# A change to a kernel

A Trainium2 kernel in raw Bass. Each change is traced through the code before it is run; then its result is given, and at the end why.

## The inputs

The reference program's inputs, by name, type and shape:

~~~text
x: float32 [8, 128, 512]
itok_B_9_3973: int32 [8]
condB_codebook: float32 [8]
L0_cond_conv_w: float32 [1, 1, 5]
L0_ffn_w_gate: float32 [1376, 512]
L0_ffn_w_up: float32 [1376, 512]
L0_ffn_w_down: float32 [512, 1376]
L1_cond_weight: float32 [512, 512]
L1_cond_scale_log: float32 [512, 4, 1]
L1_cond_lora_A: float32 [64, 512]
L1_cond_lora_B: float32 [512, 64]
L1_ffn_W_base: float32 [512, 512]
L1_ffn_b_base: float32 [512]
L1_ffn_lora_A: float32 [16, 8, 512]
L1_ffn_lora_B: float32 [16, 512, 8]
L1_ffn_router_W: float32 [16, 512]
L1_ffn_router_b: float32 [16]
L1_ffn_domain_prior: float32 [16]
L1_ffn_active: int32 [4]
~~~

## The kernel

This version passes the check below. Parts that the changes do not touch are left out, as marked.

~~~python
from contextlib import ExitStack
import concourse.bass as bass
from concourse import mybir
F32 = mybir.dt.float32
F32R = mybir.dt.float32r
BF16 = mybir.dt.bfloat16
I16 = mybir.dt.int16
I32 = mybir.dt.int32
ALU = mybir.AluOpType
ACT = mybir.ActivationFunctionType
AX = mybir.AxisListType
P = 128
NB, E, H = 8, 128, 512
F = 1376
KH = H // P
KF = -(-F // P)
FL = F - (KF - 1) * P
HT_EARLY = 8
HT_LATE = KF - HT_EARLY
CHUNKS = [(0, 464), (464, 464), (928, 448)]
NC = len(CHUNKS)
NCB = 8
NT = NCB - 1
GROUP = 128
RANK0 = 64
LORA0_FACTOR = 32.0 / RANK0
COPIES = P // RANK0
DELTA_FACTOR = LORA0_FACTOR / COPIES
NE, NACT, RK = 16, 4, 8
ZC = NACT * RK
ZL = ZC + NACT
ZS = 3 * ZC + 2
SEL_END = KH * ZL + 2 * NACT
TAPS = 5
SMALL = NCB + NB + NACT
NW = float(F * H)
QMAX = 127.0
EPS = 1e-5
WARM_HEAD = 7
HALF = TAPS // 2
HEAD = 2 * H + SMALL + KH * KH
GROUPS = [(0, 2), (2, 5), (5, NB)]
X_BY_DMA = 3
H_BY_DMA = 7
KW = KF - 1
TINY_SQUARE = 1e-36
STAND_IN = 1e-15
T_ORDER = (3, 1, 5, 0, 2, 4, 6)
SLOTS = 16
DOWN_PARTS = [(0, 3, P), (3, 3, P), (6, 2, P), (8, 2, P), (KF - 1, 1, FL)]
RESULTS = [(b, 0, H) for b in range(NB - 1)] + [(NB - 1, 0, H // 2), (NB - 1, H // 2, H)]
DOWN_BY_ACT = (1, 3)
SUMMED_BY_ACT = 3
def build(nc, x, head, lora0, w_gate_t, w_up_t, w_down_t, cond_w, w_base_t, b_base,
          lora1, router, conv_band, out):
    with ExitStack() as ctx:
        def sb(name, shape, dt=F32):
            return ctx.enter_context(nc.sbuf_tensor(name, shape, dt))
        def sem(name):
            return ctx.enter_context(nc.semaphore(name))
        bank = [ctx.enter_context(nc.psum_tensor(f"bank{i}", [P, 512], F32)) for i in range(8)]
        bank_hT = [bank[0][:].bitcast(BF16), bank[1][:].bitcast(BF16)]
        bank_hTi = [bank[0][:].bitcast(I16), bank[1][:].bitcast(I16)]
        bank_down = bank[2]
        late = slice(HT_LATE * P, HT_LATE * P + H)
        bank_xT = [bank[6][:].bitcast(BF16)[:, 0:H]] + [bank_hT[1][:, late]] * (NB - 1)
        bank_xTi = [bank[6][:].bitcast(I16)[:, 0:H]] + [bank_hTi[1][:, late]] * (NB - 1)
        bank_x1T = bank[3]
        bank_zt = [bank[2], bank[1]]
        bank_zr = bank[3]
        bank_zs = [bank[3], bank[1]]
        bank_m = [bank[0], bank[1], bank[2], bank[3]]
        bank_ms = bank[3][:, SEL_END:SEL_END + KH * ZL]
        bank_delta = [bank[2], bank[3], bank[6], bank[7]]
        bank_cb = [bank[4], bank[5], bank[4], bank[5]]
        bank_sel = bank[3]
        bank_b = bank[2]
        conv0 = (HT_LATE * P + H) // 2
        bank_conv = [bank[6][:, 512 - NB:512], bank[4][:, 512 - NB:512], bank[1][:, conv0:conv0 + NB]]
        bank_total = [bank[7][:, 0:KH], bank[7][:, 0:KH], bank[2][:, 0:len(DOWN_PARTS)]]
        bank_warm = bank[4]
        bank_g = [bank[4], bank[6]]
        bank_u = [bank[5], bank[7]]
        bank_y = [bank[i] for i in (4, 5, 6, 7, 2, 0, 4, 5, 6)]
        xs = sb("xs", [P, NB, H])
        raw = [sb("raw_gate", [P, KH * F]), sb("raw_up", [P, KH * F])]
# ... lines 87 to 129 left out
        with nc.sbuf_tensor("masks", [P, SLOTS, H], F32R) as mask_sb:
            pass
        with nc.sbuf_tensor("raw_down", [P, SLOTS, H], F32) as raw_down:
# ... lines 133 to 162 left out
        arow = sb("arow", [P, NB])
        qx = sb("qx", [P, NB])
        s_g = sb("s_g", [P, NB])
        s_u = sb("s_u", [P, NB])
# ... lines 167 to 170 left out
        w127 = sb("w127", [P, 3])
# ... lines 172 to 233 left out
        delta_done = sem("delta_done")
# ... lines 235 to 242 left out
        mask_done = sem("mask_done")
        mask_used = sem("mask_used")
        cb_ps = sem("cb_ps")
        value_done = sem("value_done")
        weff_done = sem("weff_done")
        qx_done = sem("qx_done")
        len_done = sem("len_done")
        below_done = sem("below_done")
        masked_done = sem("masked_done")
        xsum_done = sem("xsum_done")
        ymean_done = sem("ymean_done")
        conv_ps = sem("conv_ps")
        ycond_done = sem("ycond_done")
# ... lines 256 to 260 left out
        wtot_ps = sem("wtot_ps")
        wtot_read = sem("wtot_read")
        winv_done = sem("winv_done")
        tern_int = sem("tern_int")
        tern_out = sem("tern_out")
# ... lines 266 to 274 left out
        xt_ps = sem("xt_ps")
        xt_landed = [sem("xt_landed_even"), sem("xt_landed_odd")]
        ht_landed = sem("ht_landed")
        xt_done = sem("xt_done")
# ... lines 279 to 303 left out
        def chunk_no(b, c):
            return NC * b + c
        def xt_landings(b):
            return sum(1 for i in range(X_BY_DMA, b + 1) if i % 2 == b % 2)
        def ht_copies(b):
            return 2 * min(b + 1, H_BY_DMA) + 3 * max(0, b + 1 - H_BY_DMA)
# ... lines 310 to 316 left out
            def load_x(b):
                sp.dma_start(xs[:, b, :], x[b]).then_inc(ld_x[b], 16)
            def load_gate(k):
                sp.dma_start(raw_gate[:, k, :], gate_v[:, k, :]).then_inc(ld_gate[k], 16)
            def load_up(k):
                sp.dma_start(raw_up[:, k, :], up_v[:, k, :]).then_inc(ld_up[k], 16)
            def load_wbase(k):
                sp.dma_start(wbt[:, k, :], wbase_v[:, k, :]).then_inc(ld_wbase[k], 16)
# ... lines 325 to 353 left out
            def transpose_x(b):
                sp.wait_ge(xq_pool_done, b - 1)
                if b - 2 >= X_BY_DMA:
                    sp.wait_ge(xt_done, b - 1)
                sp.dma_start(xt_i[:, b % 2, :, :], xq_bits[:, b % 2, :].bitcast(I16), transpose=True)\
                    .then_inc(xt_landed[b % 2], 16)
            def transpose_h(b):
                sp.wait_ge(hint_done, b + 1)
                if b >= 1:
                    sp.wait_ge(ht_done, ht_copies(b - 1))
                sp.dma_start(ht_i, h_i[:, b % 2, :], transpose=True).then_inc(ht_landed, 16)
# ... lines 365 to 380 left out
            def scaled_weight(k):
                pool.wait_ge(inv_done, 1)
                pool.wait_ge(ld_cond[k], 16)
                v = cond[:, k, :].rearrange("p (g i) -> p g i", g=KH)
                pool.tensor_tensor(v, v, scl_inv[:, k, :].unsqueeze(2).broadcast_to([P, KH, GROUP]),
                                   ALU.mult).then_inc(condn_done, 1)
            def w_eff(k):
                pool.wait_ge(delta_done, min(k + 2, KH))
                pool.wait_ge(value_done, k + 1)
                pool.tensor_tensor(cond[:, k, :], cond[:, k, :], delta[:, k, :], ALU.add).then_inc(weff_done, 1)
            def masked_x(b):
                m = masked[:, b - GROUPS[2][0], :]
                pool.wait_ge(ld_x[b], 16)
                pool.wait_ge(len_done, 1)
                pool.tensor_scalar(m, t_iota[:], len_f[:, b:b + 1], None, ALU.is_lt).then_inc(below_done, 1)
                pool.wait_ge(below_done, b - GROUPS[2][0] + 1)
                pool.tensor_tensor(m, m, xs[:, b, :], ALU.mult).then_inc(masked_done, 1)
# ... lines 398 to 418 left out
            def x_quantise(b):
                pool.wait_ge(qx_done, 2 if b < GROUPS[2][0] else 3)
                if b - 2 < X_BY_DMA:
                    pool.wait_ge(xt_ps, b - 1)
                else:
                    pool.wait_ge(xt_landed[b % 2], 16 * xt_landings(b - 2))
                pool.tensor_scalar(xq_i[:, b % 2, :], xs[:, b, :], gate[:, b:b + 1], qx[:, b:b + 1],
                                   ALU.mult, ALU.mult).then_inc(xq_pool_done, 1)
            def residual_scale(b):
                pool.wait_ge(hscale_done, b + 1)
                pool.tensor_scalar(s_d[:, b:b + 1], harow[:, b:b + 1], w127[:, 2:3], None, ALU.mult).then_inc(sd_done, 1)
# ... lines 430 to 437 left out
        def _(act):
# ... lines 439 to 449 left out
            def diagonals(i):
                act.activation(diag_h[:, i, :], ident[:], ACT.Copy,
                               scale=step_h[:, i:i + 1].bitcast(F32)).then_inc(diag_done, 1)
                act.activation(diag_l[:, i, :], ident[:], ACT.Copy, scale=step_l[:, i:i + 1]).then_inc(diag_done, 1)
            def delta_out(k):
                act.wait_ge(*((norm_done, k + 1) if k < KH - 1 else (delta_ps, KH)))
                act.activation(delta[:, k, :], bank_delta[k][:], ACT.Copy,
                               scale=DELTA_FACTOR).then_inc(delta_done, 1)
            act.wait_ge(ident_done, 2)
            act.wait_ge(step_done, 1)
# ... lines 460 to 462 left out
            def weight_sum(i, k, src, rows=P):
                n = src.shape[1] * (src.shape[2] if len(src.shape) > 2 else 1)
                dst = junk_a[0:rows, 0:n]
                if k > 0:
                    act.wait_ge(wsum_done[i], k)
                elif i > 0:
                    act.wait_ge(wsum_done[i - 1], KH)
                if len(src.shape) > 2:
                    dst = dst.rearrange("p (j h) -> p j h", j=src.shape[1])
                act.activation(dst, src, ACT.Abs, accum_out=wsum[0:rows, i, k:k + 1]).then_inc(wsum_done[i], 1)
            for k in range(KH):
# ... lines 474 to 479 left out
                if k == 1:
# ... lines 481 to 483 left out
                    act.activation(pr[:, 0:1], pr[:, 0:1], ACT.Ln, bias=eps12[0:NE, 0:1]).then_inc(lp_done, 1)
                    act.preload_act_table_set("silu_and_others")
            def weight_sum_up(k):
                act.wait_ge(ld_up[k], 16)
                weight_sum(1, k, raw_up[:, k, :])
            def rounded_chunk(i, c):
                n = i * NC + c
                f0, w = CHUNKS[c]
                act.wait_ge(winv_done, i + 1)
                if n >= 2:
                    act.wait_ge(tern_out, n - 1)
                src = (raw_gate, raw_up)[i]
                act.activation(tern_i[:, n % 2, 0:KH * w].rearrange("p (k f) -> p k f", k=KH),
                               src[:, :, f0:f0 + w], ACT.Copy, scale=winv[:, i:i + 1]).then_inc(tern_int, 1)
            def x_evacuate(b):
                if b < X_BY_DMA:
                    act.wait_ge(xt_ps, b + 1)
                    src = bank_xTi[b].rearrange("p (k e) -> p k e", k=KH)
                else:
                    act.wait_ge(xt_landed[b % 2], 16 * xt_landings(b))
                    src = xt_i[:, b % 2, :, :]
                if b >= 2:
                    act.wait_ge(gu_ps, NC * (b - 1))
                act.activation(xq_t[:, b % 2, :, :], src, ACT.Copy).then_inc(xt_done, 1)
            def masked_sum(b):
                i = b - GROUPS[2][0]
                act.wait_ge(masked_done, i + 1)
                act.activation(masked[:, i, :], masked[:, i, :], ACT.Copy,
                               accum_out=ysum[:, b:b + 1]).then_inc(xsum_done, 1)
            def conv_out(g):
                b0, b1 = GROUPS[g]
                act.wait_ge(conv_ps, g + 1)
                act.activation(ycond[:, b0:b1], bank_conv[g][:, 0:b1 - b0], ACT.Copy).then_inc(ycond_done, 1)
            def gate_silu(g):
                b0, b1 = GROUPS[g]
                act.wait_ge(ysafe_done, g + 1)
                act.activation(ysilu[:, b0:b1], ysafe[:, b0:b1], ACT.Silu).then_inc(ysilu_done, 1)
            def m_copy(k):
                act.wait_ge(fold_ps, k + 1)
                if k == 0:
                    act.wait_ge(tern_out, 2 * NC - 1)
                act.activation(m_full[:, k, :], bank_m[k][:], ACT.Copy).then_inc(mfull_done, 1)
            def m_high(k):
                act.wait_ge(mfull_done, k + 1)
                act.activation(m_h[:, k, :], m_full[:, k, :], ACT.Copy).then_inc(mh_done, 1)
            weight_sum_up(0)
            weight_sum_up(1)
            weight_sum_up(2)
            rounded_chunk(0, 0)
            weight_sum_up(3)
            rounded_chunk(0, 1)
            conv_out(0)
            rounded_chunk(0, 2)
            gate_silu(0)
            rounded_chunk(1, 0)
            x_evacuate(0)
            rounded_chunk(1, 1)
            def weight_sum_down(i):
                j0, n, rows = DOWN_PARTS[i]
                act.wait_ge(ld_down[i], 16)
                weight_sum(2, i, raw_down[0:rows, j0:j0 + n, :], rows)
            def rounded_down(i):
                j0, n, rows = DOWN_PARTS[i]
                act.wait_ge(winv_done, 3)
                act.wait_ge(tern_out, 2 * NC + max(i - 1, 0))
                act.activation(tern_i[0:rows, i % 2, 0:n * H].rearrange("p (k f) -> p k f", k=n),
                               raw_down[0:rows, j0:j0 + n, :], ACT.Copy,
                               scale=winv[0:rows, 2:3]).then_inc(tern_int, 1)
            def silu_chunk(b, c):
                n = chunk_no(b, c)
                w = CHUNKS[c][1]
                act.wait_ge(gate_ps, n + 1)
                if n >= 2:
                    act.wait_ge(hmul_done, n - 1)
                act.activation(silu[:, n % 2, 0:w], bank_g[n % 2][:, 0:w], ACT.Silu,
                               scale=s_g[:, b:b + 1]).then_inc(silu_done, 1)
            def hidden_round(b):
                act.wait_ge(hscale_done, b + 1)
                if b >= 2:
                    act.wait_ge(ht_landed, 16 * (b - 1))
                act.activation(h_i[:, b % 2, 0:F], hbuf[b % 2], ACT.Copy,
                               scale=hq[:, b:b + 1]).then_inc(hint_done, 1)
# ... lines 566 to 584 left out
            def x1_high(b):
                act.wait_ge(x1t_ps, b + 1)
                if b == 0:
                    act.wait_ge(tern_out, 2 * NC + len(DOWN_PARTS))
                act.activation(x1t_h[:, b, :, :], bank_x1T[:].rearrange("p (k e) -> p k e", k=KH),
                               ACT.Copy).then_inc(x1h_done, 1)
            for b in range(NB + 3):
                if b < NB and b != 1:
                    silu_chunk(b, 0)
                if b == 0:
                    rounded_chunk(1, 2)
                if b == 2:
                    rounded_down(1)
                if b < NB:
                    silu_chunk(b, 1)
                if b >= 4:
                    x1_high(b - 3)
# ... lines 602 to 612 left out
                if b == NB:
                    hidden_evacuate(b - 1)
                if b == 1:
                    silu_chunk(1, 2)
                if 1 <= b < NB - 1:
                    x_evacuate(b + 1)
                if b == 0:
                    x_evacuate(1)
                if b == 2:
                    rounded_down(3)
                    for i in range(GROUPS[2][0], NB):
                        masked_sum(i)
                if b == 3:
                    gate_silu(2)
# ... lines 627 to 658 left out
        def _(pe):
            def keep_clock(n):
                for i in range(n):
                    pe.matmul(bank_warm[:], warm[:, 0:P], warm[:], start=True, stop=True)
            def lora_delta(k):
                pe.matmul(bank_delta[k][:], lora_bt[:, k * P:(k + 1) * P], lora_a,
                          start=True, stop=True).then_inc(delta_ps, 1)
# ... lines 666 to 670 left out
            def weight_total(i, dst, parts):
                if i < 2:
                    pe.wait_ge(wsum_done[i], parts)
                else:
                    pe.wait_ge(wsum_done[i], SUMMED_BY_ACT)
                    pe.wait_ge(dsum_dve_done, parts - SUMMED_BY_ACT)
                if i == 0:
                    pe.wait_ge(delta_done, KH)
                    pe.wait_ge(iota_done, 5)
                elif i == 1:
                    pe.wait_ge(wtot_read, 1)
                else:
                    pe.wait_ge(mfull_done, 3)
                pe.matmul(dst, ones[:], wsum[:, i, 0:parts], start=True, stop=True).then_inc(wtot_ps, 1)
            def selection(k):
                if k == 0:
                    pe.wait_ge(sel_done, 2)
                    pe.wait_ge(ld_exp, 32)
                    pe.wait_ge(mfull_done, KH)
                if k < KH:
                    pe.matmul(bank_sel[:, k * ZL:k * ZL + ZC], l1a[:, k * P:(k + 1) * P], sel_er[:, 0:ZC],
                              start=True, stop=True)
                    pe.matmul(bank_sel[:, k * ZL + ZC:(k + 1) * ZL], rw[:, k * P:(k + 1) * P], sel_e[:],
                              start=True, stop=True)
                else:
                    for i in range(2):
                        mm = pe.matmul(bank_sel[:, KH * ZL + i * NACT:KH * ZL + (i + 1) * NACT], pr_bc[:, i, :],
                                       sel_e[:], start=True, stop=True)
                    mm.then_inc(sel_ps, 1)
            def codebook(k):
                if k >= 2:
                    pe.wait_ge(value_done, k - 1)
                for n, t in enumerate(T_ORDER):
                    if k == 0:
                        pe.wait_ge(diag_done, 2 * (n + 1))
                    i = NT * k + n
                    pe.wait_ge(mask_done, i + 1)
                    pe.matmul(bank_cb[k][:], diag_h[:, t, :], mask[i % SLOTS], start=(n == 0), stop=False)
                    mm = pe.matmul(bank_cb[k][:], diag_l[:, t, :], mask[i % SLOTS], start=False, stop=(n == NT - 1))
                    if n < NT - 1:
                        mm.then_inc(mask_used, 1)
                mm.then_inc(cb_ps, 1)
            def fold(o, k):
                pe.wait_ge(weff_done, o + 1)
                pe.wait_ge(ld_wbase[o], 16)
                if o == 0:
                    pe.wait_ge(delta_done, 3)
                mm = pe.matmul(bank_m[k][:], cond[:, o, k * P:(k + 1) * P], wbt[:, o, :],
                               start=(o == 0), stop=(o == KH - 1))
                if o == KH - 1:
                    mm.then_inc(fold_ps, 1)
            def b_rows():
                pe.wait_ge(wtot_read, 3)
                pe.wait_ge(sel_done, 2)
                pe.wait_ge(ld_exp, 32)
                pe.matmul(bank_b[0:3 * ZC, :], sel_er[:], l1b, start=True, stop=True).then_inc(b_ps, 1)
            def conv(g):
                pe.wait_ge(ymean_done, g + 1)
                if g == 1:
                    pe.wait_ge(silu_done, 1)
                if g == 0:
                    pe.wait_ge(ld_band, 16)
                    pe.wait_ge(delta_done, KH)
                b0, b1 = GROUPS[g]
                pe.matmul(bank_conv[g][:, 0:b1 - b0], band[:], ymean[:, b0:b1], start=True,
                          stop=True).then_inc(conv_ps, 1)
            def last_fold(k):
                if k == 0:
                    pe.wait_ge(sel_read, 2)
                for o in range(KH):
                    mm = pe.matmul(bank_ms[:, k * ZL:(k + 1) * ZL], cond[:, o, k * P:(k + 1) * P],
                                   sel_f[:, o, :], start=(o == 0), stop=(o == KH - 1))
                if k == KH - 1:
                    mm.then_inc(ms_ps, 1)
            codebook(0)
            lora_delta(2)
            lora_delta(3)
            codebook(1)
            for k in range(KH):
                fold(0, k)
            codebook(2)
            weight_total(0, bank_total[0], KH)
            for k in range(KH):
                fold(1, k)
            codebook(3)
            conv(0)
            weight_total(1, bank_total[1], KH)
            for k in range(KH):
                fold(2, k)
            def x_transposes(b):
                pe.wait_ge(*((xq_done, b + 1) if b < 2 else (xq_pool_done, b - 1)))
                pe.wait_ge(ident_done, 2)
                if b == 0:
                    pe.wait_ge(ycond_done, 1)
                else:
                    pe.wait_ge(xt_done, b)
                if b == 1:
                    pe.wait_ge(mfull_done, 2)
                for k in range(KH):
                    mm = pe.transpose(bank_xT[b][:, k * P:(k + 1) * P], xq_bits[:, b % 2, k * P:(k + 1) * P],
                                      ident_b[:])
                mm.then_inc(xt_ps, 1)
            def last_columns(dst, high, low):
                for k in range(KH):
                    if k < KH - 1:
                        pe.matmul(dst[0:2 * ZL, :], m_s[:, k, :], high(k), start=(k == 0), stop=False)
                    pe.matmul(dst[0:ZL, :], m_s[:, k, 0:ZL], low(k), start=False, stop=False)
                return pe.matmul(dst[0:2 * ZL, :], m_s[:, KH - 1, :], high(KH - 1), start=False, stop=True)
            def gate_up(b, c):
                n = chunk_no(b, c)
                f0, w = CHUNKS[c]
                if c == 0:
                    pe.wait_ge(xt_done, b + 1)
                if b == 0:
                    pe.wait_ge(tern_out, NC + c + 1)
                if n == 0:
                    pe.wait_ge(value_done, KH)
                if n >= 2:
                    pe.wait_ge(silu_done, n - 1)
                if n == 4:
                    pe.wait_ge(ycond_done, 2)
                for k in range(KH):
                    mm = pe.matmul(bank_g[n % 2][:, 0:w], xq_t[:, b % 2, k, :], tern_g[:, k, f0:f0 + w],
                                   start=(k == 0), stop=(k == KH - 1))
                mm.then_inc(gate_ps, 1)
                if n >= 2:
                    pe.wait_ge(hmul_done, n - 1)
                for k in range(KH):
                    mm = pe.matmul(bank_u[n % 2][:, 0:w], xq_t[:, b % 2, k, :], tern_u[:, k, f0:f0 + w],
                                   start=(k == 0), stop=(k == KH - 1))
                mm.then_inc(gu_ps, 1)
            def hidden_transposes(b):
                pe.wait_ge(hint_done, b + 1)
                for half, (j0, j1) in enumerate(((0, HT_EARLY), (HT_EARLY, KF))):
                    if b > H_BY_DMA:
                        pe.wait_ge(ht_done, ht_copies(b - 2) + 1 + 2 * half)
                    elif half == 0:
                        pe.wait_ge(mfull_done, 1)
                    else:
                        pe.wait_ge(xt_done, X_BY_DMA)
                        pe.wait_ge(ycond_done, 3)
                    for j in range(j0, j1):
                        rows = P if j < KF - 1 else FL
                        mm = pe.transpose(bank_hT[half][0:rows, (j - j0) * P:(j - j0 + 1) * P],
                                          h_bits[:, b % 2, j * P:j * P + rows], ident_b[:])
                    mm.then_inc(ht_ps, 1)
# ... lines 817 to 830 left out
            def x1_transposes(b):
                pe.wait_ge(x1_done, b + 1)
                if b == 0:
                    pe.wait_ge(msl_done, 1)
                else:
                    pe.wait_ge(x1l_done, b)
                for k in range(KH):
                    mm = pe.transpose(bank_x1T[:, k * P:(k + 1) * P], xs[:, b, k * P:(k + 1) * P], ident[:])
                mm.then_inc(x1t_ps, 1)
            def z_logits(half):
                b0 = 4 * half
                pe.wait_ge(x1l_done, b0 + 4)
                if half == 0:
                    pe.wait_ge(x1_done, NB)
                else:
                    pe.wait_ge(ht_done, ht_copies(NB - 1))
                last_columns(bank_zt[half], lambda k: x1t_h[:, b0:b0 + 4, k, :],
                             lambda k: x1t_l[:, b0:b0 + 4, k, :]).then_inc(zlt_ps, 1)
            def z_rows():
                pe.wait_ge(zlt_done, 2)
                pe.wait_ge(rows_done, 8)
                for b in range(NB):
                    mm = pe.matmul(bank_zr[:, b * ZL:(b + 1) * ZL], zlt[:, b * P:(b + 1) * P],
                                   fold_two[0:2 * ZL, :], start=True, stop=True)
                mm.then_inc(zl_ps, 1)
# ... lines 856 to 875 left out
            def experts(n_res):
                b, h0, h1 = RESULTS[n_res]
                pe.wait_ge(zt_done, b // 4 + 1)
                pe.wait_ge(b_done, 1)
                pe.matmul(bank_y[n_res][:, h0:h1], zt[:, b, :], b_stack[:, h0:h1], start=False,
                          stop=True).then_inc(y_ps, 1)
            fold(KH - 1, 0)
            fold(KH - 1, 1)
            x_transposes(0)
            fold(KH - 1, 2)
            for b in range(NB):
                gate_up(b, 0)
                if b == 1:
                    selection(0)
                    selection(1)
                if b == 2:
                    weight_total(2, bank_total[2], len(DOWN_PARTS))
                if b == 3:
                    down(0)
                    last_fold(2)
                    last_fold(3)
                gate_up(b, 1)
                if b == 3:
                    conv(2)
                if b >= 4:
                    x1_transposes(b - 3)
                if b == 0:
                    fold(KH - 1, 3)
                    conv(1)
                if b == 1:
                    selection(2)
                    selection(3)
                if b == 2:
                    last_fold(0)
                if b - 1 >= H_BY_DMA:
                    hidden_transposes(b - 1)
                if b != 1 and b + 1 < X_BY_DMA:
                    x_transposes(b + 1)
                gate_up(b, 2)
                if b == 1:
                    x_transposes(2)
                if b == 1:
                    selection(KH)
                if b == 2:
# ... lines 920 to 952 left out
        def _(dve):
            links, links_x = [0], [0]
            def link(ins):
                links[0] += 1
                ins.then_inc(dve_chain, 1)
                dve.wait_ge(dve_chain, links[0])
# ... lines 959 to 972 left out
            def t(i):
                return th[:, i:i + 1]
# ... lines 975 to 978 left out
            def inner_thresholds():
                dve.tensor_tensor(t(1), t(1), t(3), ALU.min)
                dve.tensor_tensor(t(5), t(5), t(3), ALU.max).then_inc(th_done, 1)
            def outer_thresholds():
                dve.wait_ge(th_done, 1)
                dve.tensor_tensor(t(0), t(0), t(1), ALU.min)
                dve.tensor_tensor(t(6), t(6), t(5), ALU.max)
                dve.tensor_scalar(t(2), t(2), t(1), t(3), ALU.max, ALU.min)
                dve.tensor_scalar(t(4), t(4), t(3), t(5), ALU.max, ALU.min).then_inc(th_done, 1)
            def normalise(k):
                if k > 0:
                    dve.wait_ge(condn_done, k)
                if k < KH - 1:
                    dve.wait_ge(delta_ps, k + 1)
                else:
                    dve.wait_ge(delta_done, 1)
                for g in range(KH):
                    c = slice(g * GROUP, (g + 1) * GROUP)
                    if k == 0:
                        dve.wait_ge(condn0_done, g + 1)
                    src, inv = (bank_delta[k][:, c], inv_part) if k < KH - 1 else (delta[:, k, c], scl_inv)
                    ins = dve.scalar_tensor_tensor(cond[:, k, c], src, inv[:, k, g:g + 1], cond[:, k, c],
                                                   ALU.mult, ALU.add)
                ins.then_inc(norm_done, 1)
                dve.wait_ge(norm_done, k + 1)
            def masks(k, n0=0, n1=NT):
                for n in range(n0, n1):
                    i = NT * k + n
                    if i >= SLOTS:
                        used = i - SLOTS
                        dve.wait_ge(*((cb_ps, used // NT + 1) if used % NT == NT - 1 else
                                      (mask_used, used // NT * (NT - 1) + used % NT + 1)))
                    dve.tensor_scalar(mask[i % SLOTS], cond[:, k, :], t(T_ORDER[n]), None, ALU.is_gt)\
                        .then_inc(mask_done, 1)
            def value(k):
                dve.wait_ge(scl_done, 1)
                dve.wait_ge(cb_ps, k + 1)
                dve.wait_ge(mask_done, NT * (k + 1))
                v = cond[:, k, :].rearrange("p (g i) -> p g i", g=KH)
                dve.scalar_tensor_tensor(v, bank_cb[k][:].rearrange("p (g i) -> p g i", g=KH), cbn[:, 0:1],
                                         scl[:, k, :].unsqueeze(2).broadcast_to([P, KH, GROUP]),
                                         ALU.add, ALU.mult).then_inc(value_done, 1)
            def lengths():
                dve.tensor_copy(act_f[:], act_i)
                link(dve.tensor_copy(len_f[:], len_i))
                dve.tensor_scalar(act_n[:], act_f[:], 0.0, float(NE), ALU.is_lt, ALU.mult)
                dve.reciprocal(len_r[:], len_f[:]).then_inc(len_done, 1)
                dve.wait_ge(len_done, 1)
            def adapter_numbers():
                link(dve.tensor_tensor(act_f[:], act_f[:], act_n[:], ALU.add))
                link(dve.tensor_scalar(act_f[:], act_f[:], 0.0, float(NE - 1), ALU.max, ALU.min))
                link(dve.tensor_scalar(act8[:], act_f[:], float(RK), None, ALU.mult))
            def selectors():
                dve.wait_ge(iota_done, 4)
                act8_rep = act8[:].unsqueeze(2).broadcast_to([P, NACT, RK])
                for i in range(3):
                    dve.tensor_tensor(sel_er[:, i * ZC:(i + 1) * ZC].rearrange("p (a r) -> p a r", a=NACT),
                                      pick[:], act8_rep, ALU.is_equal)
                dve.tensor_tensor(sel_e[:], part[0:NE, 0:1].broadcast_to([NE, NACT]), act_f[0:NE, :],
                                  ALU.is_equal).then_inc(sel_done, 1)
            def x_sum(b):
                dve.wait_ge(ld_x[b], 16)
                link(dve.scalar_tensor_tensor(junk[:], t_iota[:], len_f[:, b:b + 1], xs[:, b, :], ALU.is_lt,
                                              ALU.mult, accum_out=ysum[:, b:b + 1]))
            def y_mean(g):
                o = slice(*GROUPS[g])
                dve.tensor_tensor(ymean[:, o], ysum[:, o], len_r[:, o], ALU.mult).then_inc(ymean_done, 1)
            def y_safe(g):
                o = slice(*GROUPS[g])
                dve.wait_ge(ycond_done, g + 1)
                link(dve.tensor_tensor(ytiny[:, o], ycond[:, o], ycond[:, o], ALU.mult))
                link(dve.tensor_scalar(ytiny[:, o], ytiny[:, o], TINY_SQUARE, STAND_IN, ALU.is_lt, ALU.mult))
                dve.tensor_tensor(ysafe[:, o], ycond[:, o], ytiny[:, o], ALU.add).then_inc(ysafe_done, 1)
            def y_reciprocal(g):
                o = slice(*GROUPS[g])
                dve.wait_ge(ysafe_done, g + 1)
                link(dve.reciprocal(yrec[:, o], ysafe[:, o]))
            def gates(g):
                o = slice(*GROUPS[g])
                dve.wait_ge(ysilu_done, g + 1)
                link(dve.tensor_tensor(gate[:, o], ysilu[:, o], yrec[:, o], ALU.mult))
            def weight_scale(i, src):
                dve.wait_ge(wtot_ps, i + 1)
                dve.tensor_reduce(wtot[:, i:i + 1], src, AX.X, ALU.add).then_inc(wtot_read, 1)
                dve.wait_ge(wtot_read, i + 1)
                link(dve.tensor_scalar(wscale[:, i:i + 1], wtot[:, i:i + 1], 1.0 / NW, EPS, ALU.mult, ALU.max))
                link(dve.tensor_scalar(w127[:, i:i + 1], wscale[:, i:i + 1], 1.0 / QMAX, None, ALU.mult))
                dve.reciprocal(winv[:, i:i + 1], wscale[:, i:i + 1]).then_inc(winv_done, 1)
                dve.wait_ge(winv_done, i + 1)
            def ternary(i, dst, src, n_before, rows=P, rounded_by_act=0):
                n = src.shape[1] * src.shape[2]
                tmp = tern_i[0:rows, n_before % 2, 0:n].rearrange("p (k f) -> p k f", k=src.shape[1])
                if rounded_by_act:
                    dve.wait_ge(tern_int, rounded_by_act)
                else:
                    if n_before >= 1:
                        dve.wait_ge(tern_out, n_before)
                    link(dve.tensor_scalar(tmp, src, winv[0:rows, i:i + 1], None, ALU.mult))
                dve.tensor_scalar(dst, tmp, 1.0, -1.0, ALU.min, ALU.max).then_inc(tern_out, 1)
            def x_max(b0, b1):
                link(dve.tensor_reduce(rmax[:, b0:b1], xs[:, b0:b1, :], AX.X, ALU.max, apply_absolute_value=True))
            def ternary_chunk(i, c, rounded_by_act=0):
                f0, w = CHUNKS[c]
                ternary(i, (tern_g, tern_u)[i][:, :, f0:f0 + w], (raw_gate, raw_up)[i][:, :, f0:f0 + w],
                        i * NC + c, rounded_by_act=rounded_by_act)
            def x_scales(b0, b1):
                o = slice(b0, b1)
                link(dve.tensor_tensor(arow[:, o], rmax[:, o], gate[:, o], ALU.mult))
                link(dve.tensor_scalar(arow[:, o], arow[:, o], EPS, None, ALU.max))
                link(dve.reciprocal(qx[:, o], arow[:, o]))
                dve.tensor_scalar(s_g[:, o], arow[:, o], w127[:, 0:1], None, ALU.mult)
                dve.tensor_scalar(s_u[:, o], arow[:, o], w127[:, 1:2], None, ALU.mult)
                dve.tensor_scalar(qx[:, o], qx[:, o], QMAX, None, ALU.mult).then_inc(qx_done, 1)
                links_x[0] += 1
                dve.wait_ge(qx_done, links_x[0])
            def x_quantise(b):
                dve.tensor_scalar(xq_i[:, b % 2, :], xs[:, b, :], gate[:, b:b + 1], qx[:, b:b + 1],
                                  ALU.mult, ALU.mult).then_inc(xq_done, 1)
            inner_thresholds()
            lengths()
            outer_thresholds()
            adapter_numbers()
# ... lines 1101 to 1103 left out
            normalise(1)
            masks(1, 0, 3)
            value(0)
            masks(1, 3)
            normalise(2)
            value(1)
            masks(2)
            normalise(3)
            masks(3, 0, 4)
            value(2)
            weight_scale(0, bank_total[0])
            masks(3, 4)
            x_sum(0)
            x_sum(1)
            y_mean(0)
            ternary_chunk(0, 0, rounded_by_act=1)
            x_max(0, 2)
            value(3)
            y_safe(0)
            ternary_chunk(0, 1, rounded_by_act=2)
            weight_scale(1, bank_total[1])
            y_reciprocal(0)
            gates(0)
            x_scales(0, 2)
            x_quantise(0)
            ternary_chunk(0, 2, rounded_by_act=3)
            ternary_chunk(1, 0, rounded_by_act=4)
            x_quantise(1)
            x_sum(2)
            x_sum(3)
            ternary_chunk(1, 1, rounded_by_act=5)
            x_sum(4)
            y_mean(1)
            def selection_out():
                dve.wait_ge(sel_ps, 1)
                dve.tensor_copy(sel_f[:], bank_sel[:, 0:KH * ZL].rearrange("p (k c) -> p k c", k=KH))\
                    .then_inc(sel_read, 1)
                dve.tensor_copy(lg[:, 0:2, :], bank_sel[:, KH * ZL:KH * ZL + 2 * NACT]
                                .rearrange("p (i a) -> p i a", i=2)).then_inc(sel_read, 1)
            def m_low(k):
                dve.wait_ge(mh_done, k + 1)
                dve.tensor_tensor(m_l[:, k, :], m_full[:, k, :], m_h[:, k, :].bitcast(F32),
                                  ALU.subtract).then_inc(ml_done, 1)
            def stacked_b():
                dve.wait_ge(b_full_done, 1)
                dve.wait_ge(ld_exp, 32)
                dve.wait_ge(rows_done, 5)
                link(dve.tensor_copy(b_high, b_full[:]))
                link(dve.tensor_scalar(b_full[:], b_full[:], low_row[0:ZS, :], None, ALU.mult))
                dve.scalar_tensor_tensor(b_stack[:], b_high.bitcast(F32), sign_row[0:ZS, :], b_full[:],
                                         ALU.mult, ALU.add).then_inc(b_done, 1)
                link(dve.tensor_tensor(log_prior[:], lg[:, 0, :], lg[:, 1, :], ALU.add))
            def ternary_down(i):
                j0, n, rows = DOWN_PARTS[i]
                ternary(2, tern_d[0:rows, j0:j0 + n, :], raw_down[0:rows, j0:j0 + n, :], 2 * NC + i,
                        rows, rounded_by_act=2 * NC + 1 + DOWN_BY_ACT.index(i) if i in DOWN_BY_ACT else 0)
            def weight_sum_down(i):
                j0, n, rows = DOWN_PARTS[i]
                dve.wait_ge(ld_down[i], 16)
                dve.tensor_reduce(wsum[0:rows, 2, i:i + 1], raw_down[0:rows, j0:j0 + n, :].rearrange("p j h -> p (j h)"),
                                  AX.X, ALU.add, apply_absolute_value=True).then_inc(dsum_dve_done, 1)
            def hidden_chunk(b, c):
                n = chunk_no(b, c)
                f0, w = CHUNKS[c]
                dve.wait_ge(silu_done, n + 1)
                dve.wait_ge(gu_ps, n + 1)
                if c == 0 and b >= 2:
                    dve.wait_ge(hint_done, b - 1)
                hs = hbuf[b % 2][:, f0:f0 + w]
                dve.tensor_tensor(hs, bank_u[n % 2][:, 0:w], silu[:, n % 2, 0:w], ALU.mult)\
                    .then_inc(hmul_done, 1)
                dve.wait_ge(hmul_done, n + 1)
                if c < NC - 1:
                    row_max, src = hrow[b % 2][:, F + c:F + c + 1], hs
                else:
                    row_max, src = hred[:, b:b + 1], hrow[b % 2][:, f0:F + NC - 1]
                link(dve.tensor_reduce(row_max, src, AX.X, ALU.max, apply_absolute_value=True))
            def hidden_scale(b):
                o = slice(b, b + 1)
                link(dve.tensor_scalar(harow[:, o], hred[:, o], s_u[:, o], EPS, ALU.mult, ALU.max))
                link(dve.reciprocal(hrec[:, o], harow[:, o]))
                dve.tensor_scalar(hq[:, o], hrec[:, o], QMAX, s_u[:, o], ALU.mult, ALU.mult)\
                    .then_inc(hscale_done, 1)
            def residual(b):
                o = slice(b, b + 1)
                dve.wait_ge(sd_done, b + 1)
                dve.wait_ge(down_ps, b + 1)
                dve.scalar_tensor_tensor(xs[:, b, :], bank_down[:], s_d[:, o], xs[:, b, :],
                                         ALU.mult, ALU.add).then_inc(x1_done, 1)
            def x1_low(b):
                dve.wait_ge(x1h_done, b + 1)
                dve.tensor_tensor(x1t_l[:, b, :, :], bank_x1T[:].rearrange("p (k e) -> p k e", k=KH),
                                  x1t_h[:, b, :, :].bitcast(F32), ALU.subtract).then_inc(x1l_done, 1)
            for b in range(NB + 3):
                if b < NB:
                    hidden_chunk(b, 0)
                if b == 0:
                    ternary_chunk(1, 2, rounded_by_act=6)
                    selectors()
                    dve.wait_ge(lp_done, 1)
                    dve.tensor_copy(pr_bc[:], pr.unsqueeze(2).broadcast_to([NE, 2, P])).then_inc(sel_done, 1)
                if b == 1:
                    y_reciprocal(1)
                    gates(1)
                    x_scales(2, 5)
                if b == 2:
                    ternary_down(1)
                if b == 3:
                    residual(0)
                    dve.wait_ge(msh_done, 1)
                    dve.tensor_tensor(ms_l, bank_ms.rearrange("p (k c) -> p k c", k=KH),
# ... lines 1215 to 1239 left out
                if b == 2:
                    ternary_down(4)
                    dve.wait_ge(xsum_done, NB - GROUPS[2][0])
                    y_mean(2)
                    x_max(5, 6)
                    x_max(6, 7)
                if b == 3:
                    y_reciprocal(2)
                    gates(2)
                    x_scales(5, NB)
                    x1_low(0)
                if 3 <= b <= NB + 1:
                    residual(b - 2)
                if b in (5, 6):
                    m_low(2 * (b - 5))
                    m_low(2 * (b - 5) + 1)
# ... lines 1256 to 1283 left out
def kernel(x, itok_B_9_3973, condB_codebook, L0_cond_conv_w, L0_ffn_w_gate, L0_ffn_w_up, L0_ffn_w_down,
# ... lines 1285 to 1295 left out
    layout = {
        "x": n(x),
        "lora0": np.tile(np.concatenate([n(L1_cond_lora_A), n(L1_cond_lora_B).T], axis=1), (P // RANK0, 1)),
        "head": np.concatenate([
            np.tile(np.concatenate([n(condB_codebook),
# ... lines 1301 to 1307 left out
        "b_base": np.tile(n(L1_ffn_b_base).reshape(1, H), (2, 1)),
# ... lines 1309 to 1316 left out
    for name, a in layout.items():
        a = np.ascontiguousarray(a)
        arrays[f"in_{name}"] = a
        args[name] = nc.dram_tensor(f"in_{name}", a.shape, mybir.dt.from_np(a.dtype), kind="ExternalInput").ap()
    args["out"] = nc.dram_tensor("out_x", (NB, E, H), F32, kind="ExternalOutput").ap()
# ... lines 1322 to 1325 left out
~~~

## The check

Each version is built for the chip and then run in the instruction-level simulator with its race detector on. The run must end, and the outputs must be finite and agree with the reference within bounds. A version can fail by a data race, a semaphore race, a deadlock, NaN or inf, wrong values, a read of memory that it has not written, or a refusal by the build. The simulator fills memory that was never written with NaN and refuses most reads of bytes that still belong to an earlier tile.

## Change 1, to the kernel above

~~~diff
--- before.py
+++ after.py
@@ -45,6 +45,7 @@
 KW = KF - 1
 TINY_SQUARE = 1e-36
 STAND_IN = 1e-15
+ROUNDED = ((0, 0), (0, 1), (1, 0), (1, 1), (0, 2), (1, 2))
 T_ORDER = (3, 1, 5, 0, 2, 4, 6)
 SLOTS = 16
 DOWN_PARTS = [(0, 3, P), (3, 3, P), (6, 2, P), (8, 2, P), (KF - 1, 1, FL)]
@@ -63,8 +64,8 @@
         bank_hTi = [bank[0][:].bitcast(I16), bank[1][:].bitcast(I16)]
         bank_down = bank[2]
         late = slice(HT_LATE * P, HT_LATE * P + H)
-        bank_xT = [bank[6][:].bitcast(BF16)[:, 0:H]] + [bank_hT[1][:, late]] * (NB - 1)
-        bank_xTi = [bank[6][:].bitcast(I16)[:, 0:H]] + [bank_hTi[1][:, late]] * (NB - 1)
+        bank_xT = [bank[6][:].bitcast(BF16)[:, 0:H], bank[7][:].bitcast(BF16)[:, H:2 * H], bank_hT[1][:, late]]
+        bank_xTi = [bank[6][:].bitcast(I16)[:, 0:H], bank[7][:].bitcast(I16)[:, H:2 * H], bank_hTi[1][:, late]]
         bank_x1T = bank[3]
         bank_zt = [bank[2], bank[1]]
         bank_zr = bank[3]
@@ -77,7 +78,7 @@
         bank_b = bank[2]
         conv0 = (HT_LATE * P + H) // 2
         bank_conv = [bank[6][:, 512 - NB:512], bank[4][:, 512 - NB:512], bank[1][:, conv0:conv0 + NB]]
-        bank_total = [bank[7][:, 0:KH], bank[7][:, 0:KH], bank[2][:, 0:len(DOWN_PARTS)]]
+        bank_total = [bank[7][:, 0:KH], bank[4][:, 0:KH], bank[2][:, 0:len(DOWN_PARTS)]]
         bank_warm = bank[4]
         bank_g = [bank[4], bank[6]]
         bank_u = [bank[5], bank[7]]
@@ -246,6 +247,7 @@
         value_done = sem("value_done")
         weff_done = sem("weff_done")
         qx_done = sem("qx_done")
+        steps_done = sem("steps_done")
         len_done = sem("len_done")
         below_done = sem("below_done")
         masked_done = sem("masked_done")
@@ -487,7 +489,7 @@
                 act.wait_ge(ld_up[k], 16)
                 weight_sum(1, k, raw_up[:, k, :])
             def rounded_chunk(i, c):
-                n = i * NC + c
+                n = ROUNDED.index((i, c))
                 f0, w = CHUNKS[c]
                 act.wait_ge(winv_done, i + 1)
                 if n >= 2:
@@ -529,14 +531,14 @@
             weight_sum_up(0)
             weight_sum_up(1)
             weight_sum_up(2)
+            conv_out(0)
+            weight_sum_up(3)
+            gate_silu(0)
             rounded_chunk(0, 0)
-            weight_sum_up(3)
             rounded_chunk(0, 1)
-            conv_out(0)
-            rounded_chunk(0, 2)
-            gate_silu(0)
+            x_evacuate(0)
+            x_evacuate(1)
             rounded_chunk(1, 0)
-            x_evacuate(0)
             rounded_chunk(1, 1)
             def weight_sum_down(i):
                 j0, n, rows = DOWN_PARTS[i]
@@ -553,6 +555,8 @@
                 n = chunk_no(b, c)
                 w = CHUNKS[c][1]
                 act.wait_ge(gate_ps, n + 1)
+                if c == 0:
+                    act.wait_ge(steps_done, 2 * next(g for g, (_, end) in enumerate(GROUPS) if b < end) + 2)
                 if n >= 2:
                     act.wait_ge(hmul_done, n - 1)
                 act.activation(silu[:, n % 2, 0:w], bank_g[n % 2][:, 0:w], ACT.Silu,
@@ -592,6 +596,7 @@
                 if b < NB and b != 1:
                     silu_chunk(b, 0)
                 if b == 0:
+                    rounded_chunk(0, 2)
                     rounded_chunk(1, 2)
                 if b == 2:
                     rounded_down(1)
@@ -616,8 +621,6 @@
                     silu_chunk(1, 2)
                 if 1 <= b < NB - 1:
                     x_evacuate(b + 1)
-                if b == 0:
-                    x_evacuate(1)
                 if b == 2:
                     rounded_down(3)
                     for i in range(GROUPS[2][0], NB):
@@ -678,7 +681,7 @@
                     pe.wait_ge(delta_done, KH)
                     pe.wait_ge(iota_done, 5)
                 elif i == 1:
-                    pe.wait_ge(wtot_read, 1)
+                    pe.wait_ge(value_done, 3)
                 else:
                     pe.wait_ge(mfull_done, 3)
                 pe.matmul(dst, ones[:], wsum[:, i, 0:parts], start=True, stop=True).then_inc(wtot_ps, 1)
@@ -750,21 +753,20 @@
                 fold(0, k)
             codebook(2)
             weight_total(0, bank_total[0], KH)
-            for k in range(KH):
-                fold(1, k)
+            conv(0)
             codebook(3)
-            conv(0)
             weight_total(1, bank_total[1], KH)
-            for k in range(KH):
-                fold(2, k)
             def x_transposes(b):
                 pe.wait_ge(*((xq_done, b + 1) if b < 2 else (xq_pool_done, b - 1)))
                 pe.wait_ge(ident_done, 2)
                 if b == 0:
                     pe.wait_ge(ycond_done, 1)
+                elif b == 1:
+                    pe.wait_ge(delta_done, KH)
+                    pe.wait_ge(wtot_read, 1)
                 else:
                     pe.wait_ge(xt_done, b)
-                if b == 1:
+                if b == 2:
                     pe.wait_ge(mfull_done, 2)
                 for k in range(KH):
                     mm = pe.transpose(bank_xT[b][:, k * P:(k + 1) * P], xq_bits[:, b % 2, k * P:(k + 1) * P],
@@ -782,9 +784,12 @@
                 if c == 0:
                     pe.wait_ge(xt_done, b + 1)
                 if b == 0:
-                    pe.wait_ge(tern_out, NC + c + 1)
+                    pe.wait_ge(tern_out, ROUNDED.index((1, c)) + 1)
                 if n == 0:
                     pe.wait_ge(value_done, KH)
+                    pe.wait_ge(wtot_read, 2)
+                if n == 1:
+                    pe.wait_ge(xt_done, 2)
                 if n >= 2:
                     pe.wait_ge(silu_done, n - 1)
                 if n == 4:
@@ -879,12 +884,20 @@
                 pe.wait_ge(b_done, 1)
                 pe.matmul(bank_y[n_res][:, h0:h1], zt[:, b, :], b_stack[:, h0:h1], start=False,
                           stop=True).then_inc(y_ps, 1)
-            fold(KH - 1, 0)
-            fold(KH - 1, 1)
+            fold(1, 0)
+            fold(1, 1)
+            fold(1, 2)
             x_transposes(0)
-            fold(KH - 1, 2)
+            x_transposes(1)
+            fold(1, 3)
+            for k in range(KH):
+                fold(2, k)
             for b in range(NB):
                 gate_up(b, 0)
+                if b == 0:
+                    fold(3, 0)
+                    fold(3, 1)
+                    conv(1)
                 if b == 1:
                     selection(0)
                     selection(1)
@@ -900,8 +913,8 @@
                 if b >= 4:
                     x1_transposes(b - 3)
                 if b == 0:
-                    fold(KH - 1, 3)
-                    conv(1)
+                    fold(3, 2)
+                    fold(3, 3)
                 if b == 1:
                     selection(2)
                     selection(3)
@@ -909,8 +922,6 @@
                     last_fold(0)
                 if b - 1 >= H_BY_DMA:
                     hidden_transposes(b - 1)
-                if b != 1 and b + 1 < X_BY_DMA:
-                    x_transposes(b + 1)
                 gate_up(b, 2)
                 if b == 1:
                     x_transposes(2)
@@ -1077,20 +1088,25 @@
                 dve.tensor_scalar(dst, tmp, 1.0, -1.0, ALU.min, ALU.max).then_inc(tern_out, 1)
             def x_max(b0, b1):
                 link(dve.tensor_reduce(rmax[:, b0:b1], xs[:, b0:b1, :], AX.X, ALU.max, apply_absolute_value=True))
-            def ternary_chunk(i, c, rounded_by_act=0):
+            def ternary_chunk(i, c):
                 f0, w = CHUNKS[c]
                 ternary(i, (tern_g, tern_u)[i][:, :, f0:f0 + w], (raw_gate, raw_up)[i][:, :, f0:f0 + w],
-                        i * NC + c, rounded_by_act=rounded_by_act)
-            def x_scales(b0, b1):
+                        ROUNDED.index((i, c)), rounded_by_act=ROUNDED.index((i, c)) + 1)
+            def x_rows(b0, b1):
                 o = slice(b0, b1)
                 link(dve.tensor_tensor(arow[:, o], rmax[:, o], gate[:, o], ALU.mult))
                 link(dve.tensor_scalar(arow[:, o], arow[:, o], EPS, None, ALU.max))
                 link(dve.reciprocal(qx[:, o], arow[:, o]))
-                dve.tensor_scalar(s_g[:, o], arow[:, o], w127[:, 0:1], None, ALU.mult)
-                dve.tensor_scalar(s_u[:, o], arow[:, o], w127[:, 1:2], None, ALU.mult)
                 dve.tensor_scalar(qx[:, o], qx[:, o], QMAX, None, ALU.mult).then_inc(qx_done, 1)
                 links_x[0] += 1
                 dve.wait_ge(qx_done, links_x[0])
+            def x_steps(g):
+                o = slice(*GROUPS[g])
+                dve.tensor_scalar(s_g[:, o], arow[:, o], w127[:, 0:1], None, ALU.mult).then_inc(steps_done, 1)
+                dve.tensor_scalar(s_u[:, o], arow[:, o], w127[:, 1:2], None, ALU.mult).then_inc(steps_done, 1)
+            def x_scales(g):
+                x_rows(*GROUPS[g])
+                x_steps(g)
             def x_quantise(b):
                 dve.tensor_scalar(xq_i[:, b % 2, :], xs[:, b, :], gate[:, b:b + 1], qx[:, b:b + 1],
                                   ALU.mult, ALU.mult).then_inc(xq_done, 1)
@@ -1107,33 +1123,34 @@
             masks(1, 3)
             normalise(2)
             value(1)
-            masks(2)
+            masks(2, 0, 4)
+            x_sum(0)
+            masks(2, 4)
+            x_sum(1)
+            y_mean(0)
             normalise(3)
             masks(3, 0, 4)
             value(2)
             weight_scale(0, bank_total[0])
             masks(3, 4)
-            x_sum(0)
-            x_sum(1)
-            y_mean(0)
-            ternary_chunk(0, 0, rounded_by_act=1)
+            y_safe(0)
             x_max(0, 2)
-            value(3)
-            y_safe(0)
-            ternary_chunk(0, 1, rounded_by_act=2)
-            weight_scale(1, bank_total[1])
             y_reciprocal(0)
             gates(0)
-            x_scales(0, 2)
+            x_rows(*GROUPS[0])
             x_quantise(0)
-            ternary_chunk(0, 2, rounded_by_act=3)
-            ternary_chunk(1, 0, rounded_by_act=4)
             x_quantise(1)
+            value(3)
+            ternary_chunk(0, 0)
+            weight_scale(1, bank_total[1])
+            x_steps(0)
             x_sum(2)
+            ternary_chunk(0, 1)
             x_sum(3)
-            ternary_chunk(1, 1, rounded_by_act=5)
+            ternary_chunk(1, 0)
             x_sum(4)
             y_mean(1)
+            ternary_chunk(1, 1)
             def selection_out():
                 dve.wait_ge(sel_ps, 1)
                 dve.tensor_copy(sel_f[:], bank_sel[:, 0:KH * ZL].rearrange("p (k c) -> p k c", k=KH))\
@@ -1180,6 +1197,7 @@
                 link(dve.tensor_reduce(row_max, src, AX.X, ALU.max, apply_absolute_value=True))
             def hidden_scale(b):
                 o = slice(b, b + 1)
+                dve.wait_ge(steps_done, 2 * next(g for g, (_, end) in enumerate(GROUPS) if b < end) + 2)
                 link(dve.tensor_scalar(harow[:, o], hred[:, o], s_u[:, o], EPS, ALU.mult, ALU.max))
                 link(dve.reciprocal(hrec[:, o], harow[:, o]))
                 dve.tensor_scalar(hq[:, o], hrec[:, o], QMAX, s_u[:, o], ALU.mult, ALU.mult)\
@@ -1198,14 +1216,15 @@
                 if b < NB:
                     hidden_chunk(b, 0)
                 if b == 0:
-                    ternary_chunk(1, 2, rounded_by_act=6)
+                    ternary_chunk(0, 2)
+                    ternary_chunk(1, 2)
                     selectors()
                     dve.wait_ge(lp_done, 1)
                     dve.tensor_copy(pr_bc[:], pr.unsqueeze(2).broadcast_to([NE, 2, P])).then_inc(sel_done, 1)
                 if b == 1:
                     y_reciprocal(1)
                     gates(1)
-                    x_scales(2, 5)
+                    x_scales(1)
                 if b == 2:
                     ternary_down(1)
                 if b == 3:
@@ -1246,7 +1265,7 @@
                 if b == 3:
                     y_reciprocal(2)
                     gates(2)
-                    x_scales(5, NB)
+                    x_scales(2)
                     x1_low(0)
                 if 3 <= b <= NB + 1:
                     residual(b - 2)
~~~

### Trace

1. Hunks in order.
- `ROUNDED`: order (0,0),(0,1),(1,0),(1,1),(0,2),(1,2).
- `bank_xT/xTi`: three entries; b=1 moves to bank 7, bf16 columns 512:1024.
- `bank_total[1]`: bank 7 to bank 4.
- New semaphore `steps_done`.
- `rounded_chunk`: n from `ROUNDED`; `tern_i` slot, `tern_out`.
- ACT prologue reordered; `x_evacuate(1)` pulled forward.
- `silu_chunk`: waits `steps_done`.
- ACT loop: `rounded_chunk(0, 2)` added, `x_evacuate(1)` removed.
- `weight_total(1)`: `value_done, 3` replaces `wtot_read, 1`.
- PE prologue: `conv(0)` before `codebook(3)`; folds moved.
- `x_transposes`: b=1 waits `delta_done`, `wtot_read`; `mfull_done` goes to b=2.
- `gate_up`: new `tern_out` count, `wtot_read, 2`, `xt_done, 2`.
- PE order: folds, `x_transposes(1)`, `conv(1)` moved; looped `x_transposes(b + 1)` removed.
- DVE: `ternary_chunk` reindexed; `x_scales` split into `x_rows`/`x_steps`; prologue reordered; `hidden_scale` waits `steps_done`; loop calls adapted.

2. Counts of `tern_int`/`tern_out`. ACT rounds in the order (0,0),(0,1),(1,0),(1,1),(0,2),(1,2), and DVE consumes in the same order, so n=0..5 uses slots 0,1,0,1,0,1. ACT at n≥2 waits `tern_out, n - 1`: n=2 waits 1, n=4 waits 3, n=5 waits 4, each the reader of that slot. `gate_up(0, c)` waits 3, 4, 6 for c=0,1,2; gate chunks finish at counts 1, 2, 5, so they are covered. `m_copy(0)` waits `tern_out, 5`: earlier five chunks with (1,2) last, now five chunks with (1,2) last too, so the gate chunks are all read at 5. What `m_full` overlays is left out.

3. Deadlock in the prologue? `conv(0)` needs `ymean_done` 1, given on DVE before `normalise(3)`, and `delta_done` 4. `x_sum(0..1)` need only loads. `normalise(3)` waits `delta_done, 1`, `condn_done`. `masks(3, 0, 4)`: i=21..24, used=5..8: `mask_used` 6, `cb_ps` 1, `mask_used` 7, 8, all from codebooks 0 and 1. `masks(3, 4)`: used 9..11, codebook 1. `y_safe(0)` needs `conv_out(0)`, on ACT after `weight_sum_up(2)`. `weight_total(0)` precedes `conv(0)` and needs only gate sums. `gates(0)` needs `gate_silu(0)`, which follows `weight_sum_up(3)` and waits `ysafe_done` 1. `x_evacuate(0/1)` need `x_transposes`, behind `weight_total(1)` and `fold(1, ·)`, which need `value_done` 3 and `weff_done` 2. ACT's `rounded_chunk(0,0)`, `(0,1)` need only `winv_done` 1. `value(3)` needs `cb_ps` 4, ahead on PE. `rounded_chunk(1, 0)` needs `winv_done` 2 and `tern_out` 1, both on DVE before `ternary_chunk(1, 0)`. No cycle.

4. Deadlock in the loop at b=0? `fold(3, 0)` needs `weff_done` 4, from `value(3)`; the place of `w_eff(3)` on Pool is left out. `conv(1)` needs `ymean_done` 2 and `silu_done` 1. `silu_chunk(0, 0)` follows `rounded_chunk(1, 1)`, which waits `tern_out` 2. DVE: `hidden_chunk(0, 0)` then `ternary_chunk(0, 2)`, which waits `tern_int` 5, given right after `silu_chunk(0, 0)`. `gate_up(0, 1)` waits `tern_out` 4 from the prologue's last line. Every wait has an earlier producer.

5. `steps_done`. Two increments per group; waits are 2 (b=0,1), 4 (b=2..4), 6 (b=5..7). `silu_chunk(2, 0)` needs `x_scales(1)`, on DVE in trip b=1 after `hidden_chunk(1, 0)`; `gate_up(2, 0)` already needs `qx_done` 2 from that call, via `x_quantise(2)`. The same holds for b=5 with `x_scales(2)` at trip 3. `x_steps(0)` reads `w127[:, 1:2]`, written under `link` in `weight_scale(1)` just before, and `arow`, linked in `x_rows`. Only even counts are waited on. `s_g` and `s_u` are ordered by these waits.

6. Bank 7. Users up to n=1: `lora_delta(3)`, read by `delta_out(3)`; `weight_total(0)`, read by DVE; now `x_transposes(1)`, read by ACT; `bank_u[1]` at n=1. The Trainium skill, page "PSUM — Partial Sum Buffer", states that two engines on one bank and quadrant collide even at disjoint columns, so the bank is the unit. `delta_done, KH` and `wtot_read, 1` order the transpose; `if n == 1: pe.wait_ge(xt_done, 2)` orders the up matmul. The slice is bytes 1024..2047, inside the bank, in aligned pairs.

7. Bank 4. `codebook(2)` writes, `value(2)` reads, `weight_total(1)` waits `value_done, 3`. The DVE read of the total precedes `gate_up` n=0 through `wtot_read, 2`. `conv(1)` writes columns 504:507 after `silu_done, 1`. `gate_up` n=2 writes columns 0:448 of bank 4 while `conv_out(1)` may read it? Only n=4 waits `ycond_done, 2`. `conv_out(1)` is in the left-out lines. `conv(1)` now issues before `gate_up(0, 1)`, one step earlier. If `conv_out(1)` came after `silu_chunk(0, 1)` and not after chunk 2, n=2 would be unordered with it in both versions, since `conv(1)` preceded n=2 before as well; the wait at n=4 fits a read after `silu_chunk(0, 2)`. An earlier `conv_ps` removes no edge that involved n=2.

8. Bank 6. `conv(0)` waits `delta_done, KH`; DVE's `normalise(2)` read is covered because `delta_out(2)` waits `norm_done, 3`. `x_transposes(0)` waits `ycond_done, 1`. Gate n=1 waits `xt_done, 2`, covering `x_evacuate(0)`.

9. Banks 0–3 and written-bits. `bank_m` groups open from `fold(0, k)` to `fold(3, k)`. Before the change, `x_transposes(1)` used bank 1 after `mfull_done, 2`; now the first is b=2, with that wait. `fold(3, 0..3)` still complete in k order, so `fold_ps` counts match `m_copy(k)`. `m_copy(0)` waits `tern_out` 5, reachable once ACT has passed `rounded_chunk(0, 2)`; `selection(0)` needs `mfull_done` 4 at b=1, after all folds. No `start=True` write enters banks 0–3 inside the groups.

10. Removed calls. The looped `x_transposes(b + 1)` fired only at b=0; it is replaced. `xt_ps` and `xt_done` keep the order 0,1,2. `bank_xTi[b]` is indexed only for b<3 in the printed lines. `x_evacuate(1)` lost its position after `silu_chunk(0, ·)`; it writes `xq_t` slot 1 for the first time.

11. Earlier writes into possibly shared SBUF. `x_sum(0)` (`junk`, `ysum`) now runs amid the masks; `x_quantise(0/1)`, `x_evacuate` write `xq_i`, `xq_t` earlier; `rounded_chunk(0,0/1)` later than before. `x_max(0, 2)` follows `x_sum(0/1)`, which wait on the loads; `t_iota` needs `iota_done`, and no printed DVE wait before `x_sum(0)` names it in either position: before, `weight_scale(0)` supplied it through PE's `pe.wait_ge(iota_done, 5)` and `wtot_ps`. Now `x_sum(0)` precedes `weight_scale(0)`. Remaining chain: `normalise(2)` waits `condn_done, 2` from Pool's `scaled_weight`. That orders `t_iota` if Pool issues its iota before `scaled_weight`. Those lines (365–380, 398–418, 959–972, 1101–1103) are left out, as are the allocations 87–129 and 133–162. `y_mean(0)` reads `len_r` after `len_done` and `ysum` after `link`.

12. Weighing. No printed cycle, count mismatch or unguarded bank was found. One ordering path was removed: `x_sum(0)` reading `t_iota` lost the `wtot_ps` chain, and its replacement is unprinted, so a race there is possible, not shown. The riskiest access decidable from printed lines is the transpose into bank 7, closed by `pe.wait_ge(wtot_read, 1)` and `pe.wait_ge(xt_done, 2)`. The forecast is a pass, with a data race as the main alternative.

Verdict before the run: it passes the check (chance of passing: 57 in 100).

### Result

The version passed the check.

## Why change 1 passed

A near version failed with a data race:

~~~text
PsumBankConflict: PSUM bank conflict (core 0): Activation READ(bank7) and the earlier PE WRITE(bank7) both use PSUM bank 7, partitions 0-31, and nothing orders them: the earlier instruction is PE instruction #85 and engine Activation is only synchronized with PE instructions through #84.
Prior Instruction I-705 :  PE Matmult wait:S[wtot_read]>=1 out=[dt.float32@bank7_set:[[512, 128], [1, 4]]] in=[dt.float32@wsum_set+5:[[15, 128], [1, 4]], dt.float32@ones_set:[[128, 128], [1, 128]]] start_tensor_calc=True stop_tensor_calc=True tile_size=(128, 128) tile_position=(0, 0)  update:S[wtot_ps]++1
[cut]
~~~

From that version to this one (the hunks that bear on the fault; 3 others are left out):

~~~diff
--- before.py
+++ after.py
@@ -79,5 +79,5 @@
         conv0 = (HT_LATE * P + H) // 2
         bank_conv = [bank[6][:, 512 - NB:512], bank[4][:, 512 - NB:512], bank[1][:, conv0:conv0 + NB]]
-        bank_total = [bank[7][:, 0:KH], bank[7][:, 0:KH], bank[2][:, 0:len(DOWN_PARTS)]]
+        bank_total = [bank[7][:, 0:KH], bank[4][:, 0:KH], bank[2][:, 0:len(DOWN_PARTS)]]
         bank_warm = bank[4]
         bank_g = [bank[4], bank[6]]
@@ -682,5 +682,5 @@
                     pe.wait_ge(iota_done, 5)
                 elif i == 1:
-                    pe.wait_ge(wtot_read, 1)
+                    pe.wait_ge(value_done, 3)
                 else:
                     pe.wait_ge(mfull_done, 3)
@@ -754,6 +754,7 @@
             codebook(2)
             weight_total(0, bank_total[0], KH)
+            conv(0)
             codebook(3)
-            conv(0)
+            weight_total(1, bank_total[1], KH)
             def x_transposes(b):
                 pe.wait_ge(*((xq_done, b + 1) if b < 2 else (xq_pool_done, b - 1)))
@@ -787,7 +788,7 @@
                 if n == 0:
                     pe.wait_ge(value_done, KH)
+                    pe.wait_ge(wtot_read, 2)
                 if n == 1:
                     pe.wait_ge(xt_done, 2)
-                    pe.wait_ge(wtot_read, 2)
                 if n >= 2:
                     pe.wait_ge(silu_done, n - 1)
@@ -889,5 +890,4 @@
             x_transposes(0)
             x_transposes(1)
-            weight_total(1, bank_total[1], KH)
             fold(1, 3)
             for k in range(KH):
~~~

The rule comes from the Trainium skill, page "PSUM — Partial Sum Buffer", and the message applies it: two engines on one bank and quadrant need an ordering, even at disjoint columns. The change gives bank 7 a new user: `x_transposes(1)` writes bytes 1024..2047 and `x_evacuate(1)` reads them on ACT.

In the near version `bank_total[1]` was still `bank[7][:, 0:KH]`, and `weight_total(1, ...)` was issued right after `x_transposes(1)` behind `wtot_read, 1`. That is I-705: four columns of bank 7, input `wsum_set+5`, wait `wtot_read>=1`. The message is cut before it names the ACT reader, but the printed order gives `x_evacuate(1)`: its `xt_ps` wait reaches the last transpose, the PE instruction just before the matmul (#85), which matches "through #84". The other printed ACT read of bank 7, `delta_out(3)`, was already waited for by `pe.wait_ge(delta_done, KH)`. The original kernel also kept this total in bank 7, but there `bank_xT[1]` lay in bank 1.

What keeps this version right is `bank[4][:, 0:KH]`. The next PE write to bank 7 after the transposes is then the up matmul of n=1, behind `pe.wait_ge(xt_done, 2)`. In bank 4, `pe.wait_ge(value_done, 3)` puts the total after the read in `value(2)`, and `pe.wait_ge(wtot_read, 2)` at n=0 puts the first gate matmul after DVE's read of the total. No run is shown of the move of `weight_total(1)` ahead of the transposes without the bank move.

The trace in hindsight. Steps 6 and 7 decided it: they listed users of banks 7 and 4 and quoted the ordering waits, though step 6 did not say that moving `bank_total[1]` out is what frees bank 7. Step 3 is false in "needs only gate sums": `weight_total(0)` also waits `delta_done` 4 and `iota_done` 5; no cycle results. Step 2 is false as worded in "five chunks with (1,2) last": count 5 of `tern_out` ends at (1,1) before the change and at (0,2) after it, and (1,2) is the sixth in both; its conclusion about the gate chunks holds. Step 7 guessed the place of `conv_out(1)`; steps 2, 4 and 11 rested on left-out lines (`m_full` overlay, `w_eff(3)`, `t_iota`). The pass settles those doubts for the simulator's race detector, and nothing about the chip.

To carry over. When a raw Bass change moves a PSUM tensor into a bank that has other users, list every PE write to that bank issued after the one that the reader's semaphore counts, and find the wait that holds each behind the read, or the read behind it. Disjoint columns in the same bank and quadrant do not separate two engines.
